# A change to a kernel

A Trainium2 kernel in Tile for eight cores. Each change is traced through the code before it is run; then its result is given, and at the end why.

## The kernel

This version passes the check below.

~~~python
from contextlib import ExitStack
import numpy as np
import ml_dtypes
import concourse.bass as bass
import concourse.tile as tile
from concourse import mybir
from concourse.masks import make_identity
BF = mybir.dt.bfloat16
F32 = mybir.dt.float32
ALU = mybir.AluOpType
ACTF = mybir.ActivationFunctionType
AX = mybir.AxisListType
ENG = mybir.EngineType
P = 128
NR = 8
MC = 5
F = 64
NPAN = 5
GROUPS = [list(range(8))]
LN_EPS = 1e-5
def input_shard_spec():
    c8 = ("core_a", "core_b", "hbm")
    return {"x": (c8, None), "adj": (c8, None)}
def _select_table():
    t = np.zeros((8, 40, 10), np.float32)
    for c in range(8):
        for m in range(5):
            q = c * 5 + m
            t[c, q, m if q < 16 else 5 + m] = 1.0
    return t.astype(ml_dtypes.bfloat16)
HOP = 0.13
PEHOP = 0.2
GATE = (15, 19)
LOADED = 22.8
ARRIVE = 4.25
NEXT = 0.795
HB = {0: (0, 0), 1: (1, 0), 2: (1, 1), 3: (2, 0), 4: (3, 0)}
HN = {0: 1, 1: 2, 2: 1, 3: 1}
class Order:
    def __init__(self, rings):
        self.free = {"pe": 0.0, "dve": 0.0, "act": 0.0, "pool": 0.0}
        self.done = {}
        self.waiting = {}
        self.ready = []
        self.count = 0
        self.rings = {tag: (n, []) for tag, n in rings.items()}
        self.wire = 0.0
    def add(self, key, eng, fn, deps=(), prio=0.0, at=0.0, slot=None, rel=None):
        deps = [d if isinstance(d, tuple) and len(d) == 2 and isinstance(d[1], float) else (d, None) for d in deps]
        t = dict(key=key, eng=eng, fn=fn, prio=(prio, self.count), at=at, slot=slot, rel=rel, left=0)
        self.count += 1
        for d, lat in deps:
            if d in self.done:
                self._arrive(t, d, lat)
            else:
                t["left"] += 1
                self.waiting.setdefault(d, []).append((t, lat))
        if not t["left"]:
            self.ready.append(t)
    def _arrive(self, t, d, lat):
        when, src = self.done[d]
        if lat is None:
            lat = 0.0 if src == "net" else PEHOP if "pe" in (src, t["eng"][0][0]) and not src == t["eng"][0][0] else HOP
            if src == "pe" and t["eng"][0][0] == "pe":
                lat = 0.0
        t["at"] = max(t["at"], when + lat)
    def _finish(self, key, when, src):
        self.done[key] = (when, src)
        for t, lat in self.waiting.pop(key, ()):
            self._arrive(t, key, lat)
            t["left"] -= 1
            if not t["left"]:
                self.ready.append(t)
    def run(self):
        while self.ready:
            cands = {}
            for t in self.ready:
                at = t["at"]
                if t["slot"]:
                    n, ring = self.rings[t["slot"]]
                    if len(ring) >= n:
                        if ring[-n] not in self.done:
                            continue
                        at = max(at, self.done[ring[-n]][0] + PEHOP)
                for e, dur in t["eng"]:
                    cands.setdefault(e, []).append((max(at, self.free[e]), t["prio"], dur, e, t))
            best = None
            for e, cs in cands.items():
                c = min(cs, key=lambda c: c[:2])
                if e == "pool":
                    c = min((d for d in cs if d[0] <= c[0] + 0.2), key=lambda c: (c[1], c[0]))
                if e in ("dve", "act"):
                    c = min((d for d in cs if d[0] <= c[0] + 0.3 * c[2]), key=lambda c: (c[1], c[0]))
                if best is None or c[:3] < best[:3]:
                    best = c
            start, _, dur, e, t = best
            if e == "pe":
                if start - self.free["pe"] > 0.3:
                    self.idle(int((16 if start < 9 else 15) * (start - self.free["pe"])))
            self.ready.remove(t)
            if t["slot"]:
                self.rings[t["slot"]][1].append(t["rel"])
            if len(t["eng"]) > 1:
                t["fn"](e)
            else:
                t["fn"]()
            self.free[e] = start + dur
            if e == "pool":
                go = max(start + 0.38, self.wire, min(LOADED, start + 4.2))
                self.wire = go + 0.364
                self._finish(t["key"], self.wire + 0.32, "net")
            else:
                self._finish(t["key"], start + dur, e)
        assert not self.waiting, list(self.waiting)[:5]
def kernel(tc, ins, outs):
    nc = tc.nc
    x, adj, out = ins["x"], ins["adj"], outs[0]
    table = nc.inline_tensor(_select_table(), name="chunk_select")
    with (
        tc.sbuf_pool(name="big", bufs=1) as big,
        tc.sbuf_pool(name="const", bufs=1) as cst,
        ExitStack() as late_pools,
        tc.manual_schedule(engines={ENG.PE, ENG.DVE, ENG.Activation, ENG.Pool, ENG.SP}),
    ):
        V, S, T = nc.vector, nc.scalar, nc.tensor
        early_pools = ExitStack()
        pacc = early_pools.enter_context(tc.psum_pool(name="pacc", bufs=1))
        ptr = early_pools.enter_context(tc.psum_pool(name="ptr", bufs=1))
        pz = early_pools.enter_context(tc.psum_pool(name="pz", bufs=1))
        pools = {}
        rings = {"tr": 3, "z": 1, "q": 3}
        turns = dict.fromkeys(rings, 0)
        def turn(tag, shape, dt, name):
            turns[tag] += 1
            pool = ptr if tag == "tr" else pz if tag == "z" else late("q")
            return pool.tile(shape, dt, name=name, tag=f"{tag}{turns[tag] % rings[tag]}")
        def late(which):
            if not pools:
                early_pools.close()
                pools["q"] = late_pools.enter_context(tc.psum_pool(name="psmall", bufs=1, reuse_waits="tile"))
                pools["acc"] = late_pools.enter_context(tc.psum_pool(name="pstage", bufs=1, reuse_waits="tile"))
            return pools[which]
        def sb(name, shape, dt=F32):
            return cst.tile(shape, dt, name=name)
        ident = sb("ident", [P, P], BF)
        make_identity(nc, ident[:])
        warm = sb("warm", [P, P], BF)
        V.memset(warm[:], 0.0)
        xb = sb("xb", [P, MC, F], BF)
        nc.sync.dma_start(out=xb[:], in_=x[:, :].rearrange("(m p) f -> p m f", p=P))
        wui = sb("wui", [F, 2, F], BF)
        d40 = sb("d40", [40, P], BF)
        par = sb("par", [P, 4], BF)
        nc.sync.dma_start(out=wui[:, 0, :], in_=ins["L0_gnn_W_u"][:, :])
        nc.gpsimd.dma_start(out=wui[:, 1, :], in_=ins["L0_gnn_W_i"][:, :])
        nc.gpsimd.dma_start(out=d40[0:16, :], in_=ins["L0_gnn_diag_u"][:].rearrange("(q p) -> q p", p=P))
        nc.gpsimd.dma_start(out=d40[16:40, :], in_=ins["L0_gnn_diag_i"][:].rearrange("(q p) -> q p", p=P))
        pid = S.partition_id()
        sel = sb("sel", [40, 10], BF)
        S.dma_start(out=sel[:], in_=table[bass.ds(pid, 1), :, :].rearrange("a q m -> (a q) m"))
        S.preload_act_table(ACTF.Sqrt)
        anat = {}
        gam = sb("gam", [P, F + 1], BF)
        vecs = sb("vecs", [P, 3, F], BF)
        for p in range(NPAN):
            for m in range(MC):
                t = big.tile([P, 1024], BF, name=f"an{p}_{m}")
                nc.sync.dma_start(out=t[:], in_=adj[m * P:(m + 1) * P, p * 1024:(p + 1) * 1024])
                anat[p, m] = t
                if (p, m) == (0, 0):
                    nc.sync.dma_start(out=par[:, 0:2], in_=ins["L0_gnn_par_u"][:].partition_broadcast(P))
                    nc.sync.dma_start(out=par[:, 2:4], in_=ins["L0_gnn_par_i"][:].partition_broadcast(P))
            if p == 1:
                nc.sync.dma_start(out=gam[:, 0:F], in_=ins["L0_gnn_ln_gamma"][:].partition_broadcast(P))
                nc.sync.dma_start(out=vecs[:, 0, :], in_=ins["L0_gnn_ln_beta"][:].partition_broadcast(P))
        V.memset(gam[:, F:F + 1], 1.0)
        bet, b2v, b3v = (vecs[:, i, :] for i in range(3))
        w2 = sb("w2", [P, 2, F], BF)
        w3r = sb("w3r", [F, 4, F], BF)
        def late_loads(after):
            for dst, src in (
                (b2v, ins["L2_gnn_b"][:].partition_broadcast(P)),
                (b3v, ins["L3_gnn_bias"][:].partition_broadcast(P)),
                (w2[0:F, 0, :], ins["L2_gnn_W"][64:128, :]),
                (w2[0:F, 1, :], ins["L2_gnn_W"][0:64, :]),
                (w3r[:], ins["L3_gnn_weight"][:, :, :].rearrange("k i o -> i k o")),
            ):
                load = nc.sync.dma_start(out=dst, in_=src)
                tc.add_manual_dep(load.ins, after.ins.name, mybir.DependencyInfo(mybir.DependencyClass.Sync, mybir.DependencyReason.DATA), reason="late load")
        epsc, onec = sb("epsc", [P, 1]), sb("onec", [P, 1])
        V.memset(epsc[:], LN_EPS)
        V.memset(onec[:], 1.0)
        cpad, u3, cw3 = sb("cpad", [P, MC, P], BF), sb("upad", [P, MC, P], BF), sb("cw3", [P, 4, F], BF)
        V.memset(cpad[:, :, F:P], 0.0)
        V.memset(u3[:, :, F:P], 0.0)
        V.memset(w2[F:P, :, :], 0.0)
        V.memset(cw3[F:P, :, :], 0.0)
        cenp, w3 = sb("cenp", [P, P], BF), sb("w3", [P, 4, F], BF)
        V.memset(cenp[:], 0.0)
        V.memset(w3[F:P, :, :], 0.0)
        zg = [sb(f"zg{p}", [P, NR, 80], BF) for p in range(NPAN)]
        for t in zg:
            V.memset(t[:, :, 64:65], 1.0)
        zr = [sb(f"zr{p}", [P, NR, F], BF) for p in range(NPAN)]
        rw = sb("rw", [F, 3, F], BF)
        V.tensor_scalar(rw[:, 0, :], ident[0:64, 0:64], -1.0 / 64, None, ALU.add)
        V.tensor_copy(out=cenp[0:F, 0:F], in_=rw[:, 0, :])
        STAGES = ("x1", "y", "b3", "b2", "b1")
        ev = {(s, m): sb(f"ev_{s}{m}", [P, NR, F], BF) for s in STAGES for m in range(MC)}
        ev.update({("o", m): sb(f"ev_o{m}", [P, NR * F], BF) for m in range(MC)})
        parts = [('z',), ('x1', 'y'), ('b3', 'b2'), ('b1', 'o')]
        outs_of = lambda s: [t[:] for t in zr + zg] if s == "z" else [ev[s, m][:] for m in range(MC)]
        with ExitStack() as opened:
            now = {}
            def collective(s):
                part = next(p for p in parts if s in p)
                if now.get("part") != part:
                    opened.close()
                    shared = [t for q in part for t in outs_of(q)]
                    cc = opened.enter_context(tc.collective(replica_groups=GROUPS, shared_outs=shared, sems=len(shared)))
                    now.update(part=part, cc=cc, sems=list(cc.sems))
                return now["cc"]
            collective("z")
            od = Order(rings)
            def broadcast(stage, dst, src, **pattern):
                cc = collective(stage)
                s = now["sems"].pop(0)
                inc = cc.remote_dma_broadcast_einops(dst, src, remote_sem=s, **pattern)
                cc.wait_inc(s, inc, acquire=[dst])
            def gather(key, dst, src, dep, prio):
                od.add(key, [("pool", 0.06)], lambda: broadcast("z" if key[0] == "zg" else key[1], dst, src, repeat="R p f -> S p R f"), [dep], prio)
            def vec(key, dur, fn, deps, prio, at=0.0):
                od.add(key, [("dve", dur)], fn, deps, prio, at)
            def act(key, dur, fn, deps, prio, at=0.0):
                od.add(key, [("act", dur)], fn, deps, prio, at)
            wps = turn("tr", [P, F], F32, "wps")
            for _ in range(40):
                T.matmul(wps[:], lhsT=warm[:], rhs=warm[:, 0:F], start=True, stop=True)
            od.free["pe"] = 2.5
            od.free["act"] = 3.5
            wm, pp, dsc = sb("wm", [F, 2]), sb("pp", [P, 2]), sb("dsc", [P, 2, MC])
            xt, e, et = sb("xt", [F, MC, P], BF), sb("e", [P, MC, F], BF), sb("et", [P, MC, F])
            ps = {}
            def emit_xt():
                ps["xt"] = turn("z", [F, MC, P], BF, "xtp")
                for m in range(MC):
                    T.transpose(ps["xt"][:, m, :], xb[:, m, :], ident[:])
            def emit_d():
                ps["d"] = turn("tr", [P, 10], F32, "dps")
                T.matmul(ps["d"][:], lhsT=d40[:], rhs=sel[:], start=True, stop=True)
            def emit_ep(i):
                ms = range(2 * i, min(2 * i + 2, MC))
                def f():
                    if i:
                        t = h_bank(1 + i)[:, 0:len(ms) * 3 * F].rearrange("p (m k f) -> p m k f", m=len(ms), k=3)
                    else:
                        t = turn("z", [P, 2, 3, F], F32, "ep0")
                    for j, m in enumerate(ms):
                        ps["e", m] = t[:, j, :, :]
                        T.matmul(t[:, j, :, :], lhsT=xt[:, m, :], rhs=rw[:], start=(j == 0), stop=(j == len(ms) - 1), skip_group_check=True)
                return f
            od.add("xtT", [("pe", 0.4)], emit_xt, prio=-5, at=2.5, slot="z", rel="xt")
            vec("xt", 0.4, lambda: V.tensor_copy(out=xt[:], in_=ps["xt"][:]), ["xtT"], -6)
            vec("wm", 0.14, lambda: V.tensor_reduce(wm[:], wui[:], AX.X, ALU.add), [], -5, at=3.0)
            vec("wc", 0.2, lambda: V.scalar_tensor_tensor(rw[:, 1:3, :], wm[:].unsqueeze(2).broadcast_to((F, 2, F)), -1.0 / 64, wui[:], ALU.mult, ALU.add), ["wm"], -5)
            vec("pp", 0.07, lambda: V.tensor_tensor(pp[:], par[:, 0:4:2], par[:, 1:4:2], ALU.mult), [], -5, at=3.85)
            for i in range(3):
                last = ("e", min(2 * i + 1, MC - 1))
                od.add(("ep", i), [("pe", 0.2)], emit_ep(i), ["xt", "wc"] + ["d"] * (i > 0), -5, slot=None if i else "z", rel=last)
            ex = sb("ex", [P, MC, F])
            for m in range(MC):
                act(("ex", m), 0.2, lambda m=m: S.copy(out=ex[:, m, :], in_=ps["e", m][:, 0, :]), [("ep", m // 2)], -5)
            od.add("d", [("pe", 0.06)], emit_d, [("ep", 0)], -4.5, at=3.9, slot="tr", rel="dsc1")
            for k in range(2):
                vec(f"dsc{k}", 0.13, lambda k=k: V.tensor_scalar(dsc[:, k, :], ps["d"][:, 5 * k:5 * k + 5], pp[:, k:k + 1], None, ALU.mult), ["d", "pp"], -5)
            for m in range(MC):
                vec(("et", m), 0.2, lambda m=m: V.scalar_tensor_tensor(et[:, m, :], ps["e", m][:, 1, :], dsc[:, 0, m:m + 1], ex[:, m, :], ALU.mult, ALU.add), ["dsc1", ("ex", m)], -4)
                vec(("e", m), 0.2, lambda m=m: V.scalar_tensor_tensor(e[:, m, :], ps["e", m][:, 2, :], dsc[:, 1, m:m + 1], et[:, m, :], ALU.mult, ALU.add), [("et", m)], -4)
            at, acc, seen = {}, {}, {}
            def flags(key, n):
                seen[key] = seen.get(key, 0) + 1
                return dict(start=seen[key] == 1, stop=seen[key] == n, skip_group_check=True)
            def h_bank(b):
                if b not in acc:
                    acc[b] = pacc.tile([P, 512], F32, name=f"acc_h{b}")
                return acc[b]
            def h_acc(o):
                b, j = HB[o]
                return b, h_bank(b)[:, j * 65:j * 65 + 65]
            def accumulator(s, o):
                if (s, o) not in acc:
                    acc[s, o] = late("acc").tile([P, F], F32, name=f"acc_{s}{o}", tag=f"acc{o}")
                return acc[s, o]
            def emit_t(p, m):
                def f():
                    tp = ps["T", p, m] = turn("tr", [P, 8, P], BF, f"tp{p}_{m}")
                    for b in range(8):
                        T.transpose(tp[:, b, :], anat[p, m][:, b * P:(b + 1) * P], ident[:])
                return f
            def emit_at(p, m):
                def f(eng):
                    t = at[p, m] = big.tile([P, 8, P], BF, name=f"at{p}_{m}")
                    if eng == "dve":
                        V.tensor_copy(out=t[:], in_=ps["T", p, m][:])
                    else:
                        S.copy(out=t[:], in_=ps["T", p, m][:])
                return f
            def emit_z(p, m):
                def f():
                    if ("z", p) not in ps:
                        ps["z", p] = turn("z", [P, NR, F], F32, f"zt{p}")
                    for b in range(8):
                        T.matmul(ps["z", p][:, b, :], lhsT=anat[p, m][:, b * P:(b + 1) * P], rhs=e[:, m, :], **flags(("z", p), 40))
                return f
            def emit_h(p, o, half):
                def f():
                    bank, a = h_acc(o)
                    for b in range(4 * half, 4 * half + 4):
                        T.matmul(a, lhsT=at[p, o][:, b, :], rhs=zg[p][:, b, 0:65], **flags(("h", bank), 40 * HN[bank]))
                return f
            zp, zm, gate = {}, {}, sb("gate", [1, 1], BF)
            for p in range(NPAN):
                for m in range(MC):
                    i = p * MC + m
                    arr = ARRIVE + NEXT * i + 0.2 * (i > 9)
                    od.add(("T", p, m), [("pe", 0.53)], emit_t(p, m), [("ep", 2)], prio=i + 0.5, at=arr, slot="tr", rel=("at", p, m))
                    od.add(("at", p, m), [("dve", 0.6), ("act", 0.9)], emit_at(p, m), [("T", p, m)], prio=i)
                    od.add(("z", p, m), [("pe", 0.265)], emit_z(p, m), [("e", m)], prio=i - 20, at=arr,
                           slot="z" if m == 0 else None, rel=("zp", p))
                    for half in range(2):
                        od.add(("h", p, m, half), [("pe", 0.1325)], emit_h(p, m, half), [("at", p, m), ("zg", p)], prio=100 + m * NPAN + p)
                zp[p], zm[p] = sb(f"zp{p}", [P, NR, F], BF), sb(f"zm{p}", [P, F], BF)
                zdone = [("z", p, m) for m in range(MC)]
                def emit_zp(eng, p=p):
                    (V.tensor_copy if eng == "dve" else S.copy)(out=zp[p][:], in_=ps["z", p][:])
                def emit_zr(p=p):
                    if p < 2:
                        nc.gpsimd.tensor_copy(out=gate[:], in_=anat[GATE[p] // MC, GATE[p] % MC][0:1, 0:1])
                    broadcast("z", zr[p][:], zp[p][:], rearrange="R p S f -> S p R f")
                od.add(("zp", p), [("act", 0.5), ("dve", 0.6)], emit_zp, zdone, -3)
                od.add(("zr", p), [("pool", 0.06)], emit_zr, [("zp", p)], prio=-50, at=ARRIVE + NEXT * (22 if p == 3 else GATE[min(p, 1)]))
                def reduce(p=p):
                    with nc.allow_low_precision("bf16 exchange operand"):
                        r = V.tensor_reduce(zm[p][:], zr[p][:].rearrange("p r f -> p f r"), AX.X, ALU.add)
                    if p == NPAN - 1:
                        late_loads(r)
                vec(("zm", p), 0.62, reduce, [("zr", p)], -3)
                gather(("zg", p), zg[p][:, :, 0:64], zm[p][:], ("zm", p), 0)
            xb2 = sb("xb2", [P, MC, F])
            bm, betc, b3c = sb("bm", [P, 2]), sb("betc", [P, F]), sb("b3c", [P, F])
            def emit_cp():
                ps["cp"] = turn("q", [P, 4, F], F32, "cp")
                T.matmul(ps["cp"][:], lhsT=cenp[:], rhs=w3[:], start=True, stop=True)
            for i, (n, src, dst, at0, dep) in enumerate((("bet", bet, betc, 14.5, []), ("b3", b3v, b3c, 0.0, [(("zm", NPAN - 1), 4.0)]))):
                vec(n + "m", 0.14, lambda i=i, src=src: V.tensor_reduce(bm[:, i:i + 1], src, AX.X, ALU.add), dep, 90 + 200 * i, at=at0)
                vec(n + "c", 0.14, lambda i=i, src=src, dst=dst: V.scalar_tensor_tensor(dst[:], bm[:, i:i + 1].broadcast_to((P, F)), -1.0 / 64, src, ALU.mult, ALU.add), [n + "m"], 90 + 200 * i)
            vec("xb2", 0.4, lambda: V.scalar_tensor_tensor(xb2[:], ex[:], 2.0, betc[:].unsqueeze(1).broadcast_to((P, MC, F)), ALU.mult, ALU.add), ["betc"], 90)
            act("w3a", 0.2, lambda: S.copy(out=w3[0:F, 0, :], in_=w3r[:, 3, :]), [(("zm", NPAN - 1), 4.0)], 290)
            act("w3b", 0.2, lambda: S.copy(out=w3[0:F, 1, :], in_=w3r[:, 2, :]), [(("zm", NPAN - 1), 4.0)], 290)
            act("w3c", 0.2, lambda: S.copy(out=w3[0:F, 3, :], in_=w3r[:, 0, :]), [(("zm", NPAN - 1), 4.0)], 290)
            vec("w3d", 0.14, lambda: V.tensor_tensor(w3[0:F, 2, :], w3r[:, 1, :], w3r[:, 3, :], ALU.subtract), [(("zm", NPAN - 1), 4.0)], 290)
            wm3 = sb("wm3", [F, 4])
            od.add("cp", [("pe", 0.14)], emit_cp, ["w3a", "w3b", "w3c", "w3d", ("g", "x1", 3)], 200, slot="q", rel="cw3")
            vec("cwm", 0.33, lambda: V.tensor_reduce(wm3[:], ps["cp"][0:F], AX.X, ALU.add), ["cp"], 300)
            vec("cw3", 0.33, lambda: V.scalar_tensor_tensor(cw3[0:F, :, :], wm3[:].unsqueeze(2).broadcast_to((F, 4, F)), -1.0 / 64, ps["cp"][0:F], ALU.mult, ALU.add), ["cwm"], 300)
            rdeg, xs = sb("rdeg", [P, MC]), sb("xs", [P, MC])
            tdeg = sb("tdeg", [P, MC, F + 1])
            x1, x1p, x2, xa = sb("x1", [P, MC, F], BF), sb("x1p", [P, MC, F]), sb("x2", [P, MC, F]), sb("xa", [P, MC, F])
            xw, fin = sb("xw", [P, MC, 3, F]), sb("fin", [P, MC, F])
            finb = sb("finb", [P, MC, F], BF)
            def stats(key, o, u, dep, pr, eps=epsc[:], deps=[]):
                st, mv, sd = sb(f"{key}st{o}", [P, 6]), sb(f"{key}mv{o}", [P, 2]), sb(f"{key}sd{o}", [P, 1])
                vec((key + "st", o), 0.135, lambda: V.bn_stats(st[:], u), [dep], pr)
                vec((key + "mv", o), 0.075, lambda: V.bn_aggr(mv[:], st[:]), [(key + "st", o)], pr)
                act((key + "sd", o), 0.19, lambda: S.activation(sd[:], mv[:, 1:2], ACTF.Sqrt, bias=eps), [(key + "mv", o)] + deps, pr)
                vec((key + "rs", o), 0.075, lambda: V.reciprocal(sd[:], sd[:]), [(key + "sd", o)], pr)
                return mv[:, 0:1], sd[:]
            def through(key, o, srct, dep, rhs, width, pr, deps=[]):
                t = sb(f"{key}t{o}", [P, P], BF)
                def tr():
                    ps[key, "T", o] = turn("q", [P, P], BF, f"{key}tp{o}")
                    T.transpose(ps[key, "T", o][:], srct, ident[:])
                def cpy(eng):
                    (V.tensor_copy if eng == "dve" else S.copy)(out=t[:], in_=ps[key, "T", o][:])
                def mm():
                    ps[key, o] = turn("q", [P, width // F, F], F32, f"{key}p{o}")
                    T.matmul(ps[key, o][:], lhsT=t[:], rhs=rhs[:], start=True, stop=True)
                od.add((key + "T", o), [("pe", 0.07)], tr, [dep], pr, slot="q", rel=(key + "c", o))
                od.add((key + "c", o), [("act", 0.18), ("dve", 0.14)], cpy, [(key + "T", o)], pr)
                od.add((key + "mm", o), [("pe", width / 1950)], mm, [(key + "c", o)] + deps, pr, slot="q", rel=(key + "rel", o))
            def units_done(s, o):
                return [("h", p, m, i) for p in range(NPAN) for m in range(MC) for i in range(2) if HB[m][0] == HB[o][0]] if s == "h" else [(s, o, k, i) for k in range(MC) for i in range(2)]
            def epi0(o, pr):
                a = lambda: h_acc(o)[1]
                sq, var, sd, t, u = sb(f"sq{o}", [P, F]), sb(f"var{o}", [P, 1]), sb(f"sd0{o}", [P, 1]), tdeg[:, o, :], sb(f"u{o}", [P, F])
                act(("sq", o), 0.2, lambda: S.activation(sq[:], a()[:, 0:64], ACTF.Square, scale=0.125, accum_out=var[:]), units_done("h", o), pr)
                vec(("t", o), 0.135, lambda: V.tensor_tensor(t, a(), gam[:], ALU.mult), [("sq", m) for m in range(MC) if HB[m][0] == HB[o][0]], pr)
                act(("sd0", o), 0.19, lambda: S.activation(sd[:], var[:], ACTF.Sqrt, bias=epsc[:]), [("sq", o)], pr)
                en = sb(f"en0{o}", [P, 1])
                vec(("u0", o), 0.196, lambda: V.scalar_tensor_tensor(u[:], xb2[:, o, :], sd[:], t[:, 0:F], ALU.mult, ALU.add), [("sd0", o), ("t", o), "xb2"], pr)
                act(("en0", o), 0.094, lambda: S.activation(en[:], sd[:], ACTF.Square, scale=LN_EPS ** 0.5), [("sd0", o)], pr + 1)
                mean, rs = stats("l0", o, u[:], ("u0", o), pr, en[:], [("en0", o)])
                vec(("x1", o), 0.223, lambda: V.tensor_scalar(x1[:, o, :], u[:], mean, rs, ALU.subtract, ALU.mult), [("l0rs", o)], pr)
                gather(("g", "x1", o), ev["x1", o][:], x1[:, o, :], ("x1", o), pr)
                act(("x1p", o), 0.33, lambda: S.activation(x1p[:, o, :], x1[:, o, :], ACTF.Identity, scale=0.9, bias=onec[:], accum_out=xs[:, o:o + 1]), [("x1", o)], pr + 60)
            yos = [sb(f"yo{o}", [P, F], BF) for o in range(MC)]
            def epi1(o, pr):
                a = lambda: acc["x1", o]
                j, os, mu, c = sb(f"j1{o}", [P, F]), sb(f"os{o}", [P, 1]), sb(f"mu{o}", [P, 1]), cpad[:, o, 0:F]
                vec(("os", o), 0.135, lambda: V.scalar_tensor_tensor(j[:], a()[:], -0.01, x1[:, o, :], ALU.mult, ALU.mult, accum_out=os[:]), units_done("x1", o), pr)
                vec(("mu", o), 0.075, lambda: V.scalar_tensor_tensor(mu[:], xs[:, o:o + 1], 1.0 / 64, os[:], ALU.mult, ALU.add), [("os", o), ("x1p", o)], pr)
                vec(("c", o), 0.223, lambda: V.tensor_scalar(c, x1p[:, o, :], os[:], mu[:], ALU.add, ALU.subtract), [("mu", o)], pr)
                j2, ssq, rs = sb(f"j1s{o}", [P, F]), sb(f"ssq{o}", [P, 1]), sb(f"l1rs{o}", [P, 1])
                through("y", o, cpad[:, o, :], ("c", o), w2, 128, pr)
                act(("l1sq", o), 0.24, lambda: S.activation(j2[:], c, ACTF.Square, scale=0.125, accum_out=ssq[:]), [("c", o)], pr + 1)
                act(("l1sd", o), 0.19, lambda: S.activation(rs[:], ssq[:], ACTF.Sqrt, bias=epsc[:]), [("l1sq", o)], pr + 1)
                vec(("l1rs", o), 0.075, lambda: V.reciprocal(rs[:], rs[:]), [("l1sd", o)], pr)
                yp = lambda k: ps["y", o][:, k, :]
                yo = yos[o]
                vec(("yo", o), 0.192, lambda: V.tensor_scalar(yo[:], yp(0), rs[:], None, ALU.mult), [("ymm", o), ("l1rs", o)], pr)
                gather(("g", "y", o), ev["y", o][:], yo[:], ("yo", o), pr)
                vec(("yrel", o), 0.196, lambda: V.scalar_tensor_tensor(xa[:, o, :], yp(1), rs[:], b2v, ALU.mult, ALU.add), [("yo", o)], pr + 5)
                act(("x2", o), 0.2, lambda: S.activation(x2[:, o, :], c, ACTF.Copy, scale=rs[:]), [("l1rs", o), ("c", o)], pr + 60)
            def epi2(o, pr):
                a = lambda: acc["y", o]
                zz, r, j, ss, bo = sb(f"zz{o}", [P, F]), sb(f"r{o}", [P, F]), sb(f"j2{o}", [P, F]), sb(f"ss{o}", [P, 1]), sb(f"bo3{o}", [P, F], BF)
                vec(("zz", o), 0.196, lambda: V.scalar_tensor_tensor(zz[:], a()[:], rdeg[:, o:o + 1], xa[:, o, :], ALU.mult, ALU.add), units_done("y", o) + [("yrel", o), "rdeg"], pr)
                vec(("ss", o), 0.135, lambda: V.scalar_tensor_tensor(j[:], zz[:], 0.0, zz[:], ALU.max, ALU.mult, accum_out=ss[:]), [("zz", o)], pr)
                act(("r", o), 0.147, lambda: S.activation(r[:], zz[:], ACTF.Relu), [("zz", o)], pr)
                act(("nr", o), 0.094, lambda: S.activation(ss[:], ss[:], ACTF.Sqrt), [("ss", o)], pr)
                vec(("nm", o), 0.07, lambda: V.tensor_scalar(ss[:], ss[:], 1e-12, None, ALU.max), [("nr", o)], pr)
                en = sb(f"en{o}", [P, 1])
                vec(("u3", o), 0.196, lambda: V.scalar_tensor_tensor(u3[:, o, 0:F], x2[:, o, :], ss[:], r[:], ALU.mult, ALU.add), [("nm", o), ("r", o), ("x2", o)], pr)
                act(("en", o), 0.1, lambda: S.activation(en[:], ss[:], ACTF.Square, scale=LN_EPS ** 0.5), [("nm", o)], pr + 1)
                mean, rs = stats("l2", o, u3[:, o, 0:F], ("u3", o), pr + 1, en[:], [("en", o)])
                through("b", o, u3[:, o, :], ("u3", o), cw3, 256, pr, ["cw3"])
                vec(("bo3", o), 0.192, lambda: V.tensor_scalar(bo[:], ps["b", o][:, 0, :], rs, None, ALU.mult), [("bmm", o), ("l2rs", o)], pr)
                gather(("g", "b3", o), ev["b3", o][:], bo[:], ("bo3", o), pr)
                act(("brel", o), 0.304, lambda: S.activation(xw[:, o, :, :], ps["b", o][:, 1:4, :], ACTF.Copy, scale=rs), [("bo3", o)], pr + 5)
                vec(("f0", o), 0.223, lambda: V.tensor_scalar(fin[:, o, :], u3[:, o, 0:F], mean, rs, ALU.subtract, ALU.mult), [("l2rs", o), ("bo3", MC - 1)], pr + 150)
                vec(("f1", o), 0.135, lambda: V.tensor_tensor(fin[:, o, :], fin[:, o, :], xw[:, o, 2, :], ALU.add), [("f0", o), ("brel", o)], pr + 150)
                vec(("f2", o), 0.135, lambda: V.tensor_tensor(fin[:, o, :], fin[:, o, :], b3c[:], ALU.add), [("f1", o)], pr + 150)
            def epi34(s, nxt, o, pr):
                bo = sb(f"bo_{s}{o}", [P, F], BF)
                k = 0 if s == "b3" else 1
                vec((s, "bo", o), 0.196, lambda: V.scalar_tensor_tensor(bo[:], acc[s, o][:], 2.0, xw[:, o, k, :], ALU.mult, ALU.add), units_done(s, o) + [("brel", o)], pr)
                gather(("g", nxt, o), ev[nxt, o][:], bo[:], (s, "bo", o), pr)
                if s == "b3":
                    vec(("fin", o), 0.135, lambda: V.tensor_tensor(finb[:, o, :], fin[:, o, :], bo[:], ALU.subtract), [("f2", o), (s, "bo", o)], pr + 150)
            def epi5(o, pr):
                a, ob, sq, rs = lambda: acc["b1", o][:], sb(f"ob{o}", [P, F], BF), sb(f"sq5{o}", [P, F]), sb(f"rs5{o}", [P, 1])
                act(("sq5", o), 0.24, lambda: S.activation(sq[:], a(), ACTF.Square, scale=0.125, accum_out=rs[:]), units_done("b1", o), pr)
                act(("sd5", o), 0.19, lambda: S.activation(rs[:], rs[:], ACTF.Sqrt, bias=epsc[:]), [("sq5", o)], pr)
                vec(("rs5", o), 0.075, lambda: V.reciprocal(rs[:], rs[:]), [("sd5", o)], pr)
                vec(("ob", o), 0.192, lambda: V.tensor_scalar(ob[:], a(), rs[:], None, ALU.mult), [("rs5", o)], pr)
                def fin_out():
                    g = ev["o", o]
                    broadcast("o", g[:], ob[:], repeat="R (a b) f -> S (R a) (b f)", sizes=dict(b=8))
                    for m, eng in {2: (), 3: (), 4: ((3, S), (2, S), (4, nc.sync))}.get(o, ((o, nc.sync),)):
                        eng.dma_start(out=out[:, :].rearrange("(r m a b) f -> m r a (b f)", m=MC, a=16, b=8)[m], in_=ev["o", m][:])
                od.add(("g", "o", o), [("pool", 0.06)], fin_out, [("ob", o)], pr)
            def unit(s, o, k, half):
                def f():
                    a = accumulator(s, o)
                    if s == "b1" and k == MC - 1 and half:
                        T.matmul(a[:], lhsT=ident[:], rhs=finb[:, o, :], **flags((s, o), 41))
                    for r in range(4 * half, 4 * half + 4):
                        kc = r * MC + k
                        T.matmul(a[:], lhsT=at[kc // 8, o][:, kc % 8, :], rhs=ev[s, k][:, r, :], **flags((s, o), 41 if s in ("y", "b1") else 40))
                    if s == "y" and k == o and half:
                        T.matmul(a[:], lhsT=ident[:], rhs=yos[o][:], **flags((s, o), 41))
                return f
            for o in range(MC):
                epi0(o, 100 + o)
            vec("rd0", 0.07, lambda: V.tensor_scalar(rdeg[:], tdeg[:, :, F], 1.0, 1.0, ALU.add, ALU.max), [("x1", m) for m in range(MC)], 160)
            vec("rdeg", 0.08, lambda: V.reciprocal(rdeg[:], rdeg[:]), ["rd0"], 160)
            reads = {"x1": lambda o: [((n, m), -10.0) for n in ("t", "sq") for m in range(MC)], "y": lambda o: [("os", o)], "b3": lambda o: [("zz", o)],
                     "b2": lambda o: [("b3", "bo", o)], "b1": lambda o: [("b2", "bo", o)]}
            for i, s in enumerate(STAGES):
                base = 200 * (i + 1)
                for o in range(MC):
                    for k in range(MC):
                        prio = base + 5 * o + k
                        for half in range(2):
                            od.add((s, o, k, half), [("pe", 0.1325)], unit(s, o, k, half), [("g", s, k)] + [("at", p, o) for p in range(NPAN)] + reads[s](o) + [("fin", o)] * (s == "b1" and k == MC - 1), prio)
                    pr = base - 50 + o
                    if s == "x1":
                        epi1(o, pr)
                    elif s == "y":
                        epi2(o, pr)
                    elif s == "b1":
                        epi5(o, pr)
                    else:
                        epi34(s, STAGES[i + 1], o, pr)
            def idle(n):
                if pools:
                    s = max((i for i, s in enumerate(STAGES) if ("g", s, 0) in od.done or (STAGES[max(i - 1, 0)], 0, MC - 1, 1) in od.done), default=0)
                    s = STAGES[s]
                    if (s, 0) in seen or s == "x1" or not all(d in od.done for d in reads[s](0)):
                        return
                    t = accumulator(s, 0)
                elif ("h", 0) in seen:
                    return
                else:
                    t = h_acc(0)[1]
                for _ in range(n):
                    T.matmul(t[:, 0:F], lhsT=warm[:], rhs=warm[:, 0:F], start=True, stop=True)
            od.idle = idle
            od.run()
~~~

## The check

Each version is built for the chip and then run in the instruction-level simulator with its race detector on. The run must end, and the outputs must be finite and agree with the reference within bounds. A version can fail by a data race, a semaphore race, a deadlock, NaN or inf, wrong values, a read of memory that it has not written, or a refusal by the build. The simulator fills memory that was never written with NaN and refuses most reads of bytes that still belong to an earlier tile. Tile gives a tile its slot at its first write; tiles of one tag take their slots in the order in which the code first writes them, while other ready work may be reordered; a deadlock over slots is found when the kernel is built.

## Change 1, to the kernel above

~~~diff
--- before.py
+++ after.py
@@ -31,8 +31,8 @@
 HOP = 0.13
 PEHOP = 0.2
 GATE = (15, 19)
-LOADED = 22.8
-ARRIVE = 4.25
+LOADED = 21.9
+ARRIVE = 3.3
 NEXT = 0.795
 HB = {0: (0, 0), 1: (1, 0), 2: (1, 1), 3: (2, 0), 4: (3, 0)}
 HN = {0: 1, 1: 2, 2: 1, 3: 1}
@@ -151,10 +151,11 @@
         wui = sb("wui", [F, 2, F], BF)
         d40 = sb("d40", [40, P], BF)
         par = sb("par", [P, 4], BF)
-        nc.sync.dma_start(out=wui[:, 0, :], in_=ins["L0_gnn_W_u"][:, :])
-        nc.gpsimd.dma_start(out=wui[:, 1, :], in_=ins["L0_gnn_W_i"][:, :])
+        S.dma_start(out=wui[:, 0, :], in_=ins["L0_gnn_W_u"][:, :])
         nc.gpsimd.dma_start(out=d40[0:16, :], in_=ins["L0_gnn_diag_u"][:].rearrange("(q p) -> q p", p=P))
         nc.gpsimd.dma_start(out=d40[16:40, :], in_=ins["L0_gnn_diag_i"][:].rearrange("(q p) -> q p", p=P))
+        nc.gpsimd.dma_start(out=par[:, 0:2], in_=ins["L0_gnn_par_u"][:].partition_broadcast(P))
+        nc.gpsimd.dma_start(out=par[:, 2:4], in_=ins["L0_gnn_par_i"][:].partition_broadcast(P))
         pid = S.partition_id()
         sel = sb("sel", [40, 10], BF)
         S.dma_start(out=sel[:], in_=table[bass.ds(pid, 1), :, :].rearrange("a q m -> (a q) m"))
@@ -168,8 +169,7 @@
                 nc.sync.dma_start(out=t[:], in_=adj[m * P:(m + 1) * P, p * 1024:(p + 1) * 1024])
                 anat[p, m] = t
                 if (p, m) == (0, 0):
-                    nc.sync.dma_start(out=par[:, 0:2], in_=ins["L0_gnn_par_u"][:].partition_broadcast(P))
-                    nc.sync.dma_start(out=par[:, 2:4], in_=ins["L0_gnn_par_i"][:].partition_broadcast(P))
+                    nc.sync.dma_start(out=wui[:, 1, :], in_=ins["L0_gnn_W_i"][:, :])
             if p == 1:
                 nc.sync.dma_start(out=gam[:, 0:F], in_=ins["L0_gnn_ln_gamma"][:].partition_broadcast(P))
                 nc.sync.dma_start(out=vecs[:, 0, :], in_=ins["L0_gnn_ln_beta"][:].partition_broadcast(P))
@@ -261,16 +261,16 @@
                 return f
             od.add("xtT", [("pe", 0.4)], emit_xt, prio=-5, at=2.5, slot="z", rel="xt")
             vec("xt", 0.4, lambda: V.tensor_copy(out=xt[:], in_=ps["xt"][:]), ["xtT"], -6)
-            vec("wm", 0.14, lambda: V.tensor_reduce(wm[:], wui[:], AX.X, ALU.add), [], -5, at=3.0)
+            vec("wm", 0.14, lambda: V.tensor_reduce(wm[:], wui[:], AX.X, ALU.add), [], -5, at=3.4)
             vec("wc", 0.2, lambda: V.scalar_tensor_tensor(rw[:, 1:3, :], wm[:].unsqueeze(2).broadcast_to((F, 2, F)), -1.0 / 64, wui[:], ALU.mult, ALU.add), ["wm"], -5)
-            vec("pp", 0.07, lambda: V.tensor_tensor(pp[:], par[:, 0:4:2], par[:, 1:4:2], ALU.mult), [], -5, at=3.85)
+            vec("pp", 0.07, lambda: V.tensor_tensor(pp[:], par[:, 0:4:2], par[:, 1:4:2], ALU.mult), [], -5, at=4.3)
             for i in range(3):
                 last = ("e", min(2 * i + 1, MC - 1))
                 od.add(("ep", i), [("pe", 0.2)], emit_ep(i), ["xt", "wc"] + ["d"] * (i > 0), -5, slot=None if i else "z", rel=last)
             ex = sb("ex", [P, MC, F])
             for m in range(MC):
                 act(("ex", m), 0.2, lambda m=m: S.copy(out=ex[:, m, :], in_=ps["e", m][:, 0, :]), [("ep", m // 2)], -5)
-            od.add("d", [("pe", 0.06)], emit_d, [("ep", 0)], -4.5, at=3.9, slot="tr", rel="dsc1")
+            od.add("d", [("pe", 0.06)], emit_d, [("ep", 0)], -4.5, at=3.6, slot="tr", rel="dsc1")
             for k in range(2):
                 vec(f"dsc{k}", 0.13, lambda k=k: V.tensor_scalar(dsc[:, k, :], ps["d"][:, 5 * k:5 * k + 5], pp[:, k:k + 1], None, ALU.mult), ["d", "pp"], -5)
             for m in range(MC):
@@ -323,9 +323,9 @@
                 for m in range(MC):
                     i = p * MC + m
                     arr = ARRIVE + NEXT * i + 0.2 * (i > 9)
-                    od.add(("T", p, m), [("pe", 0.53)], emit_t(p, m), [("ep", 2)], prio=i + 0.5, at=arr, slot="tr", rel=("at", p, m))
+                    od.add(("T", p, m), [("pe", 0.53)], emit_t(p, m), [], prio=i + 0.5, at=arr, slot="tr", rel=("at", p, m))
                     od.add(("at", p, m), [("dve", 0.6), ("act", 0.9)], emit_at(p, m), [("T", p, m)], prio=i)
-                    od.add(("z", p, m), [("pe", 0.265)], emit_z(p, m), [("e", m)], prio=i - 20, at=arr,
+                    od.add(("z", p, m), [("pe", 0.265)], emit_z(p, m), [("e", m)] + [("z", p, 0)] * (m > 0), prio=i - 20, at=arr,
                            slot="z" if m == 0 else None, rel=("zp", p))
                     for half in range(2):
                         od.add(("h", p, m, half), [("pe", 0.1325)], emit_h(p, m, half), [("at", p, m), ("zg", p)], prio=100 + m * NPAN + p)
~~~

### Trace

1. The diff, in order.
 - `LOADED` and `ARRIVE` drop to 21.9 and 3.3: numbers in the emission model only.
 - `wui[:, 0, :]` moves from the SP queue to the ACT queue. `wui[:, 1, :]` moves from Pool to SP, behind `an0_0`.
 - The two `par` loads move from SP to Pool.
 - `wm`, `pp` and `d` get new earliest times.
 - `T` loses its dependency on `("ep", 2)`: PSUM tag `tr`, three slots.
 - `z` with m > 0 gains a dependency on `("z", p, 0)`: PSUM tag `z`, one slot.

2. The constants. Do `LOADED` and `ARRIVE` reach the chip? `LOADED` enters only `go = max(start + 0.38, self.wire, min(LOADED, start + 4.2))`, and `ARRIVE` only the `at=` values. They change the order in which instructions are written, not the data they wait for. An adjacency tile used before it has landed is held by the semaphore Tile derives from the DMA write. What matters is that no new emission order breaks an unmodelled dependency.

3. The DMA moves. `wui` is [64, 2, 64]: the ACT load fills index 0 and the SP load index 1, so all bytes are written. `wm` and `wc` are the readers, emitted from `od.run()` after every load. `par` is [128, 4]: columns 0:2 and 2:4 are both loaded before `pp` is emitted. No read precedes its writer in program order, and Tile places the waits.

4. Legality of the moves. The Trainium skill ties a dtype-casting DMA to the GpSimd queue. `W_i` leaves that queue for SP, so would it cast? `W_u` already went by SP into the same BF tile, and `x` and `adj` do likewise. The inputs' dtype is not printed; `W_i` is the sibling of `W_u`, which makes a difference unlikely. The `par` broadcasts have a repeating source, which the skill allows, and 128 short rows each, well inside any descriptor budget.

5. ACT neighbours. `S.dma_start` for `wui` stands before `partition_id` and the `sel` load. It waits for no compute, so nothing on ACT is held behind an unfinished producer.

6. First trips on PE. `xtT` runs at 2.5 to 2.9 on tag z0. `xt` on DVE runs about 3.1 to 3.5, `wm` 3.5 to 3.64, `wc` 3.77 to 3.97, so `ep0` is ready near 4.17. `T(0,0)` is now ready at 3.3 and goes first. The 0.4 gap calls `idle(6)`, which writes `h_acc(0)`, bank tile `acc_h0`. `ep1` and `ep2` use `h_bank(2)` and `h_bank(3)`, so those dummy matmuls touch neither. The first real `h` matmul there has `start=True`, which clears the bits and overwrites.

7. Slots of `tr`. `wps` took turn 1 (tr1) outside the ring list. `T(0,0)` takes turn 2 (tr2). `T(0,1)`, ready at 4.095, precedes `ep0` and takes turn 3 (tr0). `d`, after `ep0`, takes turn 4 (tr1), the slot of `wps`, whose only accessors are earlier PE matmuls. The next tile, `T(0,2)`, takes tr2 and needs `ring[-3]`, namely `("at", 0, 0)`, already emitted. The ring and the tags agree even though `d` is no longer first.

8. Can the early transposes deadlock with `d`? A `T` needs only `anat` and `ident`; its release is an `at` copy on DVE or ACT, needing only that `T`. `d` needs `d40` and `sel`, and its release `dsc1` needs `pp`, hence Pool DMAs that wait for no PE work. `dsc0` also reads d's bank; it has the same inputs and priority and a lower count, so it is emitted before `dsc1`. No cycle over slots arises: every reuse is emitted after all readers of the previous tenant.

9. Slot of `z`. Tenants in order: `xt`, `ep0`, `zt0` and onwards. `ep0` holds data for m = 0 and 1; release is `("e", 1)`. Could `e0` be emitted after it? `ex0`, `et0`, `e0` each precede their m = 1 twins in count, and `e0` is ready once `et0` ends plus 0.13, while `e1` needs `et1`, which runs later on the same DVE. `e0` is therefore first, and the `ex` and `et` readers are upstream of both.

10. The new `z` dependency. `z(p,0)` alone checks the ring; a `z(p,m)` issued before it would create the tile unchecked. `[("z", p, 0)] * (m > 0)` now rules that out. For p = 0, `z(0,0)` waits for `e1` through the slot and `z(0,1)` follows. For p = 2, `z(2,0)` waits for `zp1`, which needs only the five `z(1,*)`. For p = 4 the same with `zp3`. No `z(p,0)` depends on its own successors, so the list drains. `flags(("z", p), 40)` still starts once and stops at the 40th.

11. Reads without a listed dependency. `xb2` reads `ex` with only `betc` as dependency. `betm` starts no earlier than 14.5; the `ex` copies are ready soon after `ep2`, around 5 to 6, with priority -5 against positive ones for the `at` copies. The writer is still emitted first by a wide margin.

12. Pool change. `late()` closes the early pools at the first `q` or `acc` tile. `x1` units require every `t` and `sq`, hence all `h`, hence all `at` and `zg`. `through` and `cp` come later still. Bank totals stay 4 + 3 + 1 = 8, then 3 + 5 = 8.

13. Collectives. Does a shifted order mix parts? An `x1` gather needs all of `h`, so all `zr` and `zg` broadcasts precede it; a `b3` gather needs `y` units, so all `y` gathers precede it. Semaphores are popped in one emission order shared by all cores. The gate copies read anat tiles that are loaded in every order.

14. Weighing. The riskiest new access is the early `T` in tag `tr` around `d`; it is closed by `if ring[-n] not in self.done: continue` together with the matching turn count. The arithmetic is unchanged. The remaining doubt is the unprinted dtype of `W_i` and finer emission order late in the kernel. The forecast is that the version will pass.

Verdict before the run: it passes the check (chance of passing: 87 in 100).

### Result

The version passed the check.

## Why change 1 passed

A near version deadlocked:

~~~text
concourse.bass_interp.DeadlockException: Deadlock detected!
Tile zt1_618 (needed by I-619, InstMatmult from kernel.py::313) is waiting for a slot of tag 'z0' of pool 'pz' (bufs=1); all of that tag's slots are held by zt0_579.
If the tiles on a line above must be live at the same time, raise bufs= for their tag or give some of them another tag.
Core 0, ins I-620, InstMatmult from kernel.py::313 deadlocked waiting for instruction I-619, InstMatmult from kernel.py::313 to start in instruction I-620
Core 0, ins I-621, InstMatmult from kernel.py::313 deadlocked waiting for instruction I-620, InstMatmult from kernel.py::313 to start in instruction I-621
[cut]
~~~

From that version to this one:

~~~diff
--- before.py
+++ after.py
@@ -326,5 +326,5 @@
                     od.add(("T", p, m), [("pe", 0.53)], emit_t(p, m), [], prio=i + 0.5, at=arr, slot="tr", rel=("at", p, m))
                     od.add(("at", p, m), [("dve", 0.6), ("act", 0.9)], emit_at(p, m), [("T", p, m)], prio=i)
-                    od.add(("z", p, m), [("pe", 0.265)], emit_z(p, m), [("e", m)], prio=i - 20, at=arr,
+                    od.add(("z", p, m), [("pe", 0.265)], emit_z(p, m), [("e", m)] + [("z", p, 0)] * (m > 0), prio=i - 20, at=arr,
                            slot="z" if m == 0 else None, rel=("zp", p))
                     for half in range(2):
~~~

The easiest place to break is the single slot of tag `z`. `emit_z` creates `zt{p}` at whichever `("z", p, m)` is emitted first, but only m = 0 carries `slot="z" if m == 0 else None`, so only m = 0 is checked against `ring[-n] not in self.done`.

The line that keeps it right is `[("e", m)] + [("z", p, 0)] * (m > 0)`. Every later trip now follows the checked one, and `zt1` cannot be opened before `("zp", 0)` has been emitted.

The near version differs in that line alone. Its message says `zt1_618`, needed by I-619, waits for slot `z0`, held by `zt0_579`, with I-620 and I-621 waiting in line behind I-619. A trip of panel 1 with m > 0 was thus emitted too early. PE then stood on it, while the release of `zt0` likely needed work queued behind it on PE; the rest of the cycle is cut from the message.

The kernel before the change also lacked the guard. Likely its emission order protected it: `ARRIVE = 4.25`, and `T` held until `("ep", 2)`. Which of the two mattered is not run.

The rule comes from the code and the message: a tile takes its slot at its first write, so in tag `z` the first writer must be the checked one.

On a chip. No chip run of this version is shown, and a pass in the simulator leaves that open.

The trace in hindsight. The forecast was right. Step 10 decided it: it names the unchecked tile creation and quotes the guard.

False words: step 13, "an `x1` gather needs all of `h`". `t` and `sq` wait only for the units of their own PSUM bank, 10 for o = 0 and 20 for o = 1 or 2. Its conclusion survives, since those units span all five panels and so need every `zg`. Step 11, "positive ones for the `at` copies": `("at", 0, 0)` has priority 0; the order still holds.

Step 14 calls the early `T` the riskiest access; the near run shows it was the `z` slot. Step 4 rested on the unprinted dtype of `W_i`; the pass settles that the build accepts the load.

To carry over. When emission times or dependencies move in a self-scheduled kernel, find every unit that can be the first writer of a shared-slot tile, and check that each one carries the slot test, depends on the unit that does, or depends on the readers of the previous tenant.
